# A change to a kernel

A Trainium2 kernel in raw Bass. Each change is traced through the code before it is run; then its result is given, and at the end why.

## The inputs

The reference program's inputs, by name, type and shape:

~~~text
L0_attn_x: float32 [8, 256, 128]
L0_attn_norm_w: float32 [128]
L0_attn_in_proj_w: float32 [772, 128]
L0_attn_conv_w: float32 [256, 4]
L0_attn_conv_b: float32 [256]
L0_attn_A_log: float32 [4]
L0_attn_D: float32 [4]
L0_attn_dt_bias: float32 [4]
L0_attn_out_proj_w: float32 [128, 256]
L0_ffn_norm_gamma: float32 [128]
L0_ffn_slot_norm_gamma: float32 [128]
L0_ffn_slot_embeds: float32 [8, 64, 128]
L0_ffn_w1: float32 [8, 128, 512]
L0_ffn_b1: float32 [8, 512]
L0_ffn_w2: float32 [8, 512, 128]
L0_ffn_b2: float32 [8, 128]
L0_c: float32 [8, 128]
L0_wmod: float32 [128, 768]
~~~

## The kernel

This version passes the check below. Parts that the changes do not touch are left out, as marked.

~~~python
import concourse.bass as bass
from concourse import mybir
from contextlib import ExitStack
def kernel_body(
    nc: bass.Bass,
    x: bass.AP,
    norm_w: bass.AP,
    in_proj_w: bass.AP,
    conv_w: bass.AP,
    conv_b: bass.AP,
    A_log: bass.AP,
    D: bass.AP,
# ... lines 13 to 24 left out
):
# ... lines 26 to 29 left out
    B, L, DM = x.shape
    H = A_log.shape[0]
# ... lines 32 to 34 left out
    E, S, _ = slot_embeds.shape
    HID = w1.shape[2]
    P = 128
    CT = DI // P
    NT = L // P
    SL = E * S
    MT = SL // P
    HC = HID // P
    BP = 2
    TP = BP * NT
    W = BP * L
# ... lines 46 to 54 left out
    with ctx:
        def sb(name, shape, dt=fp32):
            return ctx.enter_context(nc.sbuf_tensor(name, shape, dt))
        per_pass = {}
        def sem(name, count=1):
            per_pass[name] = count
            return name, [ctx.enter_context(nc.semaphore(f"{name}_{j}")) for j in range(2)]
        def wait(eng, s, j, it, k=None):
            name, sems = s
            n = per_pass[name]
            eng.wait_ge(sems[j], it * n + (n if k is None else k))
# ... lines 66 to 99 left out
        RB1, RB2 = 0, E * HC
# ... lines 101 to 103 left out
        VR = RSG + 1
        vec_nat = sb("vec_nat", [VR, P])
        vecT = sb("vecT", [P, VR])
# ... lines 107 to 113 left out
        slotsT = sb("slotsT", [P, E, B, S])
# ... lines 115 to 118 left out
        xin = two("xin", [P, TP, P])
# ... lines 120 to 126 left out
        xntok = two("xntok", [P, TP, P])
        xnT = two("xnT", [P, W])
# ... lines 129 to 133 left out
        dv = two("dv", [P, 8, TP * H])
# ... lines 135 to 140 left out
        xn2tok = two("xn2tok", [P, TP, P + 1])
# ... lines 142 to 146 left out
        dtx = [t[:, :, :].rearrange("p k t -> p (k t)").rearrange("p (t c) -> p t c", t=TP) for t in xcT]
        xn2T = CTr
        slots = [t[:, :].rearrange("p (m d) -> p m d", m=MT) for t in BT]
        bank = [ctx.enter_context(nc.psum_tensor(f"bank{i}", [P, 512], fp32)) for i in range(8)]
        s_c, s_vec, s_wmod, s_wmod_b, s_w, s_dt, s_wo, s_se, s_small = [
            ctx.enter_context(nc.semaphore(n))
# ... lines 153 to 156 left out
        s_act0 = ctx.enter_context(nc.semaphore("s_act0"))
# ... lines 158 to 166 left out
        basis_done = sem("basis_done", 2)
        xn_done = sem("xn_done")
        xnT_ps = sem("xnT_ps")
# ... lines 170 to 190 left out
        seg_done = sem("seg_done", 6)
# ... lines 192 to 214 left out
        slotsT_done = sem("slotsT_done", 2)
        STEPS = {"norm1": 2, "rest": 18}
        own_norm1 = sem("own_norm1", STEPS["norm1"])
        own_rest = sem("own_rest", STEPS["rest"])
        w1_sb = two("w1_sb", [P, HID])
        w2_sb = two("w2_sb", [P, HC, P])
# ... lines 221 to 226 stand in the diff
        gelu_done = sem("gelu_done", HC)
        s_rows_bc = ctx.enter_context(nc.semaphore("s_rows_bc"))
        eo_sum = ctx.enter_context(nc.semaphore("eo_sum"))
        eo_ps = ctx.enter_context(nc.semaphore("eo_ps"))
        eo_done = ctx.enter_context(nc.semaphore("eo_done"))
# ... lines 232 to 236 left out
        mod_dram = nc.dram_tensor("mod_dram", (B, 6 * P), fp32, kind="Internal").ap()
        PASSES = B // (2 * BP)
        EARLY = B - BP
        VV, NABS, EDT, U, U2, PP, DTH, WD = range(8)
        U4 = NABS
        POOL_VAR1, POOL_MS1, POOL_DT, POOL_BASIS, POOL_VAR, POOL_MS = 1, 2, 2, 13, 14, 16
        N_VEC, N_SMALL = 16 * 6, 16 * (3 + H)
# ... lines 244 to 255 left out
        def pipeline(eng, visits, once=()):
            todo = sorted([(turns[j + 2 * it], n, j, it) for n, (turns, _) in enumerate(visits)
                           for it in range(PASSES) for j in range(2)]
# ... lines 259 to 266 left out
        def tile_cols(t, n=P):
            return slice(t * n, t * n + n)
        block = ctx.enter_context(nc.Block())
        @block.sync
        def _(sp):
            x_v = x.rearrange("b (n p) d -> p (b n) d", p=P)
            out_v = out.rearrange("b (n p) d -> p (b n) d", p=P)
            def load_x(j, it):
                sp.dma_start(xin[j][:, :, :], x_v[:, bass.ds(it * 2 * TP + j * TP, TP), :]).then_inc(x_in[1][j], 16)
            sp.dma_start(c_nat[:, :], c).then_inc(s_c, 16)
            load_x(0, 0)
            sp.dma_start(w_nat[:, :, :],
                         in_proj_w[0:ROW_BLOCKS * P, :].rearrange("(n p) d -> p n d", p=P)).then_inc(s_w, 16)
            load_x(1, 0)
            sp.dma_start(wmod_sb[:, 2 * P:6 * P], wmod[:, 2 * P:6 * P]).then_inc(s_wmod_b, 16)
            sp.dma_start(convw[:, :, :], conv_w.rearrange("(c p) k -> p c k", p=P)).then_inc(s_small, 16)
            sp.dma_start(dtb_row[:, :],
                         dt_bias.rearrange("(o h) -> o h", o=1).broadcast_to((P, H))).then_inc(s_small, 16)
            sp.dma_start(expA_row[:, :],
                         A_log.rearrange("(o h) -> o h", o=1).broadcast_to((P, H))).then_inc(s_small, 16)
            for h in range(H):
                sp.dma_start(d_col[(h % 2) * HD:(h % 2 + 1) * HD, h // 2:h // 2 + 1],
                             D[h:h + 1].rearrange("(o h) -> o h", o=1).broadcast_to((HD, 1))).then_inc(s_small, 16)
            sp.dma_start(se_nat[:, :, :],
                         slot_embeds.rearrange("(n a) s d -> (a s) n d", a=P // S)).then_inc(s_se, 16)
            sp.dma_start(wo_nat[:, :], out_proj_w).then_inc(s_wo, 16)
            def load_mods(j, it):
                m0 = 2 if it == 0 else 0
                for bi in range(BP):
                    sp.dma_start(mods_bc[j][:, bi, m0:5, :].rearrange("p m d -> p (m d)"),
                                 mod_dram[bass.ds(it * 2 * BP + (j * BP + bi), 1), m0 * P:5 * P].broadcast_to((P, (5 - m0) * P))
                                 ).then_inc(mods_in[1][j], 16)
            sp.wait_ge(s_dve0, DVE_GATED)
            sp.dma_start(mod_dram, mod_rows[:, :, :].rearrange("b m d -> b (m d)")).then_inc(s_mod, 16)
            sp.wait_ge(s_mod, 16)
            for j in range(2):
                load_mods(j, 0)
            def next_x(j, it):
                if it == 0:
                    return
                wait_before(sp, basis_done, j, it)
                load_x(j, it)
            def next_mods(j, it):
                if it == 0:
                    return
                wait_before(sp, h2_done, j, it)
                load_mods(j, it)
            def send_parts(j, it):
                wait(sp, ksm_done, j, it)
                if j == 1 and it == 0:
                    sp.wait_ge(s_act0, ACT_RSM)
                wait_before(sp, y_ps, j, it)
                sp.dma_start(rsm[j][0:3, :, :], ksm[j][PART_ROW:PART_ROW + 3 * H, :]).then_inc(rsm_in[1][j], 16)
            pipeline(sp, [((4, 3, 2, 5), next_x), ((6, 7, 8, 9), next_mods), ((0, 1, 10, 11), send_parts)])
            def load_w1(j, it):
                sp.dma_start(w1_sb[j][:, :], w1[bass.ds(it * 2 + j, 1), :, :].rearrange("o d h -> d (o h)")
                             ).then_inc(w1_in[1][j], 16)
            def load_w2(j, it):
# ... lines 325 to 330 stand in the diff
                load_w2(j, 0)
            wait(sp, slotsT_done, 0, PASSES - 1)
            sp.dma_start(gate_bc, mod_dram[:, 5 * P:6 * P].rearrange("(o b) d -> o b d", o=1).broadcast_to((P, B, P))
                         ).then_inc(s_rows_bc, 16)
            for e in range(2):
                sp.dma_start(b2_bc[e * S:(e + 1) * S, :, :],
                             b2.rearrange("(o m e) d -> o e m d", o=1, e=2)[:, e, :, :].broadcast_to((S, MT, P))
                             ).then_inc(s_rows_bc, 16)
            for it in range(E // 2 - 1):
                for j in range(2):
                    wait(sp, hid_ps, j, it)
                    load_w1(j, it + 1)
                sp.wait_ge(eo_ps, 2 * (it + 1))
                for j in range(2):
                    load_w2(j, it + 1)
            for it in range(B // 2):
                for j in range(2):
                    for n in range(NT):
                        wait(sp, y_out, j, it, n + 1)
                        t = (it * 2 + j) * NT + n
                        sp.dma_start(out_v[:, bass.ds(t, 1), :], x1tok[:, bass.ds(t, 1), :]).then_inc(y_sent[1][j], 16)
            for j in range(2):
                wait(sp, y_sent, j, B // 2 - 1)
        @block.gpsimd
        def _(pool):
# ... lines 356 to 372 left out
            nc.gpsimd.tensor_tensor(blk[:, 0, :], ident[:, PART_ROW:PART_ROW + H],
                                    ident[:, PART_ROW + H:PART_ROW + 2 * H], ALU.add).then_inc(s_pool, 1)
            pool.wait_ge(s_pool, 15)
            nc.gpsimd.tensor_tensor(blk[:, 1, :], blk[:, 0, :],
                                    ident[:, PART_ROW + 2 * H:PART_ROW + 3 * H], ALU.add).then_inc(s_pool, 1)
            def slot_roots():
                pool.wait_ge(s_act0, ACT_SE)
# ... lines 380 to 382 left out
            def inverse_root(kind, done, at, ready, src, k, tiles):
                def visit(j, it):
                    wait(pool, done, j, it, k)
                    nc.gpsimd.tensor_scalar(root[j][:, tiles], src(j)[:, tiles],
                                            (LN_EPS, RMS_EPS, NORM_FLOOR ** 2 / DM)[kind], None,
                                            ALU.max if kind == 2 else ALU.add).then_inc(pool_own[1][j], 1)
                    wait(pool, pool_own, j, it, at)
                    nc.gpsimd.tensor_tensor(root[j][:, tiles], root[j][:, tiles], neg_half[:, tiles], ALU.pow
                                            ).then_inc(ready[1][j], 1)
# ... lines 392 to 396 left out
            def add_basis(j, it):
# ... lines 398 to 405 left out
                nc.gpsimd.tensor_tensor(basis[j][:, :, :], basis[j][:, :, :], xin[j][:, :, :], ALU.add
                                        ).then_inc(basis_done[1][j], 1)
            variances = lambda j: mv[j][:, :, 1]
            mean_squares = lambda j: ms[j][:, :]
            def gate_weights(j, it):
                if it == 0:
                    pool.wait_ge(s_act0, ACT_WO)
# ... lines 413 to 416 left out
                q.then_inc(basis_done[1][j], 1)
            def softplus(j, it):
# ... lines 419 to 432 left out
                nc.gpsimd.tensor_tensor(d[:, PP, :], d[:, PP, :], d[:, U4, :], ALU.mult).then_inc(pool_own[1][j], 1)
                wait(pool, pool_own, j, it, POOL_DT + 5)
                nc.gpsimd.tensor_tensor(d[:, PP, :], d[:, PP, :], d[:, EDT, :], ALU.add).then_inc(pool_own[1][j], 1)
                wait(pool, pool_own, j, it, POOL_DT + 6)
                nc.gpsimd.tensor_tensor(d[:, PP, :], d[:, PP, :], d[:, U4, :], ALU.mult).then_inc(pool_own[1][j], 1)
                wait(pool, pool_own, j, it, POOL_DT + 7)
                nc.gpsimd.tensor_tensor(d[:, PP, :], d[:, PP, :], d[:, DTH, :], ALU.add).then_inc(pool_own[1][j], 1)
                wait(pool, pool_own, j, it, POOL_DT + 8)
                nc.gpsimd.tensor_tensor(d[:, PP, :], d[:, PP, :], d[:, U, :], ALU.mult).then_inc(pool_own[1][j], 1)
                wait(pool, pool_own, j, it, POOL_DT + 9)
                nc.gpsimd.tensor_tensor(d[:, DTH, :], d[:, PP, :], d[:, VV, :], ALU.add).then_inc(pool_own[1][j], 1)
                if it == 0:
                    pool.wait_ge(s_act0, ACT_SMALL)
# ... lines 446 to 456 left out
            for j in range(2):
                wait(pool, slotsT_done, j, PASSES - 1)
            nc.gpsimd.memset(eo[:, :, :, P:P + 1], 1.0).then_inc(s_eo_ones, 1)
        @block.tensor
        def _(pe):
            def mm(o, lhsT, rhs, start=True, stop=True):
                return nc.tensor.matmul(o, lhsT, rhs, start=start, stop=stop)
            pe.wait_ge(s_pool, POOL_IDENT)
            pe.wait_ge(s_c, 16)
            nc.tensor.transpose(bank[0][:, P:P + B], c_nat[:, :], ident[0:B, 0:B]).then_inc(s_pe0, 1)
# ... lines 467 to 470 left out
            def first_mods(j):
# ... lines 472 to 476 left out
                nc.tensor.matmul(o[:, :, 1, :], one.broadcast_to((P, P)), one.unsqueeze(1).broadcast_to((P, BP, P)),
                                 start=False, stop=True, skip_group_check=True).then_inc(s_pe0, 1)
# ... lines 479 to 483 left out
            nc.tensor.transpose(bank[2][:, 2 * P:2 * P + H], dt_nat[:, :], ident[0:H, 0:H]).then_inc(s_pe0, 1)
# ... lines 485 to 499 left out
            def t_slot_embeds():
                pe.wait_ge(s_act0, ACT_SE_UNIT)
# ... lines 502 to 505 left out
            def t_xn(j, it):
                wait(pe, xn_done, j, it)
                wait_before(pe, comb_done, j, it)
                if j == 1 and it == 0:
                    pe.wait_ge(s_act0, ACT_WO)
                for t in range(TP):
                    q = nc.tensor.transpose(bank[4 * j + 3][:, tile_cols(t)], xntok[j][:, t, 0:P], ident[:, :])
                q.then_inc(xnT_ps[1][j], 1)
            def t_xn2(bi):
                def visit(j, it):
                    wait(pe, xn2_done, j, it, bi + 1)
                    for n in range(NT):
                        q = nc.tensor.transpose(bank[4 * j + bi][:, L + n * P:L + (n + 1) * P],
                                                xn2tok[j][:, bi * NT + n, 0:P], ident[:, :])
                    q.then_inc(xn2T_ps[1][j], 1)
                return visit
            def project1(j, it):
                b0, b1, b2, b3 = bank[4 * j:4 * j + 4]
                wait(pe, xnT_done, j, it)
                if it == 0:
                    pe.wait_ge(s_act0, (ACT_WIN, ACT_SN)[j])
# ... lines 527 to 530 left out
                mm(b0[:, :], winT[:, X0:X0 + P], xnT[j][:, :]).then_inc(proj_ps[1][j], 1)
                mm(b1[:, :], winT[:, X0 + P:X0 + 2 * P], xnT[j][:, :]).then_inc(proj_ps[1][j], 1)
                wait_before(pe, slotsT_done, j, it)
                mm(b2[:, :], winT[:, B0:B0 + P], xnT[j][:, :]).then_inc(proj_ps[1][j], 1)
            def project2(j, it):
                wait(pe, nabs_done, j, it)
                mm(bank[4 * j + 3][:, :], winT[:, C0:C0 + P], xnT[j][:, :]).then_inc(proj_ps[1][j], 1)
                wait(pe, xbc_done, j, it, 3)
                mm(bank[4 * j + 2][:, :], winT[:, Z0:Z0 + P], xnT[j][:, :]).then_inc(z_ps[1][j], 1)
            def project3(j, it):
                wait(pe, xbc_done, j, it, 4)
                mm(bank[4 * j + 3][:, :], winT[:, Z0 + P:Z0 + 2 * P], xnT[j][:, :]).then_inc(z_ps[1][j], 1)
            def scores(j, it):
                wait(pe, xbc_done, j, it)
                for bi in range(BP):
# ... lines 546 to 549 left out
                    mm(o[:, L:L + P], BT[j][:, t0 + P:t0 + L], CTr[j][:, t0 + P:t0 + L]).then_inc(g_ps[1][j], 1)
            def running_sums(j, it):
# ... lines 552 to 554 left out
                mm(o[:, 0:TP * H], causal[:, :], dv[j][:, WD, :], stop=False)
                w4 = dv[j][:, WD, :].rearrange("p (b n h) -> p b n h", b=BP, n=NT)
                o4 = o[:, 0:TP * H].rearrange("p (b n h) -> p b n h", b=BP, n=NT)
                mm(o4[:, :, 1, :], ones_sq[:, :], w4[:, :, 0, :], start=False).then_inc(cum_ps[1][j], 1)
            def part_rows(j, it):
                wait(pe, parts_done, j, it)
                o = bank[4 * j + 2][:, :].bitcast(bf16)
                for t in range(TP):
                    q = nc.tensor.transpose(o[:, tile_cols(t)], Q[j][:, t, :], ident_b[:, :])
                q.then_inc(parts_ps[1][j], 1)
            def t_xh(j, it):
                for bi in range(BP):
                    wait(pe, g_done, j, it, bi + 1)
                    wait(pe, silu_done, j, it, 4)
                    for n in range(NT):
                        for k in range(CT):
                            t = bi * NT + n
                            q = nc.tensor.transpose(bank[4 * j + bi][:, tile_cols(n * CT + k)],
                                                    xhT[j][:, k, tile_cols(t)], ident[:, :])
                    q.then_inc(xht_ps[1][j], 1)
            def segment(f):
                def visit(j, it):
# ... lines 577 to 583 left out
                    if f >= 2:
                        wait(pe, seg_done, j, it, f - 1)
                    if g < 2:
                        mm(o[:, :], ksm[j][:, bi * L:bi * L + P],
                           rsm[j][:, 2 * g:2 * g + 2, bi * L:(bi + 1) * L], stop=False)
                        mm(o[:, :].rearrange("p (h t) -> p h t", h=2)[:, :, 0:P], ident_b[:, :],
                           future[:, :].unsqueeze(1).broadcast_to((P, 2, P)), start=False).then_inc(seg_ps[1][j], 1)
                    else:
                        mm(o[:, :], ksm[j][:, bi * L + P:bi * L + L],
                           rsm[j][:, :, bi * L + P:(bi + 1) * L], stop=False)
                        mm(o[:, :].rearrange("p (h t) -> p h t", h=H), ident_b[:, :],
                           future[:, :].unsqueeze(1).broadcast_to((P, H, P)), start=False).then_inc(seg_ps[1][j], 1)
                return visit
            def y_of(bi):
                def visit(j, it):
                    wait(pe, dtx_done, j, it, bi + 1)
                    if it == 0:
                        pe.wait_ge(s_act0, ACT_SMALL)
                    for k in range(CT):
                        nc.tensor.matmul(bank[4 * j + bi][:, k * L:(k + 1) * L], diag_d[:, k, :],
                                         xhT[j][:, k, bi * L:(bi + 1) * L], start=k == 0, stop=False,
                                         skip_group_check=True)
                    wait(pe, m_done, j, it, 3 * bi + 3)
                    for g in range(NT):
                        for h in range(H):
                            o = bank[4 * j + bi][(h % 2) * HD:(h % 2 + 1) * HD, (h // 2) * L:(h // 2 + 1) * L]
                            if g == 0:
                                s = seg_m[j][:, h // 2, (h % 2) * L:(h % 2 + 1) * L]
                            else:
                                o, s = o[:, P:L], seg_m[j][:, 2, tile_cols(h)]
                            q = nc.tensor.matmul(o, dtx[j][:, bi * NT + g, h * HD:(h + 1) * HD], s, start=False,
                                                 stop=g == NT - 1, skip_group_check=True)
                    q.then_inc(y_ps[1][j], 1)
                return visit
            def project_out(bi):
                def visit(j, it):
                    wait(pe, yg_done, j, it, bi + 1)
                    wait(pe, basis_done, j, it)
                    for n in range(NT):
                        t = bi * NT + n
                        for k in range(CT):
                            q = mm(bank[4 * j + bi][:, tile_cols(n)], xhT[j][:, k, tile_cols(t)], wo_gated[j][:, bi, k, :],
                                   start=k == 0, stop=k == CT - 1)
                    q.then_inc(o_ps[1][j], 1)
# ... lines 628 to 630 left out
            def by_slot(j, bi, n):
                return bank[4 * j + (0, 2)[bi] + n]
            def logits(bi):
                def visit(j, it):
                    wait(pe, xn2T_done, j, it, bi + 1)
                    if bi:
# ... lines 637 to 642 stand in the diff
                return visit
            def t_logits(bi):
                def visit(j, it):
                    if bi:
                        wait(pe, slotsT_done, j, it, bi)
                    else:
                        wait(pe, xn2T_done, j, it, 2)
                    wait(pe, lt_done, j, it, 2 * bi + 2)
                    for m in range(MT):
                        o = by_slot(j, bi, m // 2)
                        for n in range(NT):
                            at = (m % 2) * L + n * P
                            q = nc.tensor.matmul(o[:, at:at + P], lt_sb[j][:, n, tile_cols(m)], ident[:, :],
                                                 is_transpose=True, start=at == 0, stop=at == 512 - P,
                                                 skip_group_check=True)
                        if m % 2:
                            q.then_inc(ls_ps[1][j], 1)
                return visit
            def shifts(bi):
                def visit(j, it):
                    wait(pe, rshift_done, j, it, bi + 1)
                    wait(pe, cshift_done, j, it, bi + 1)
                    for n in range(NT):
                        for m in range(MT):
                            q = nc.tensor.matmul(by_token(j, bi, n)[:, tile_cols(m)],
                                                 cshift[j][:, m:m + 1].broadcast_to((P, P)), neg_ident[:, :],
                                                 start=False, stop=True, skip_group_check=True)
                        q.then_inc(shift_ps[1][j], 1)
                    for m2 in range(2):
                        for n in range(NT):
                            q = nc.tensor.matmul(by_slot(j, bi, m2)[:, :].rearrange("p (m t) -> p m t", m=2)[:, :, tile_cols(n)],
                                                 rshift[j][:, n:n + 1].broadcast_to((P, P)),
                                                 neg_ident[:, :].unsqueeze(1).broadcast_to((P, 2, P)),
                                                 start=False, stop=True, skip_group_check=True)
                        q.then_inc(shift_ps[1][j], 1)
                return visit
            def fill_slots(bi):
                def visit(j, it):
                    wait(pe, disp_done, j, it, 2 * bi + 2)
                    for m in range(MT):
                        o = by_token(j, bi, m // 2)[:, (m % 2) * (P + 1):(m % 2 + 1) * (P + 1)]
                        for n in range(NT):
                            q = mm(o, e_disp[j][:, n, tile_cols(m)], xn2tok[j][:, bi * NT + n, :],
                                   start=n == 0, stop=n == NT - 1)
                        if m % 2:
                            q.then_inc(slots_ps[1][j], 1)
                return visit
            def t_slots(bi):
                def visit(j, it):
                    wait(pe, slots_done, j, it, bi + 1)
                    wait(pe, comb_done, j, it, 2 * bi + 2)
                    for m in range(MT):
                        q = nc.tensor.transpose(bank[4 * j + 2][:, tile_cols(m)], slots[j][:, m, :], ident[:, :])
                    q.then_inc(slotsT_ps[1][j], 1)
                return visit
            visits = [((2, 7, 61, 64), t_xn), ((4, 9, 65, 68), project1), ((6, 11, 66, 70), project2),
# ... lines 699 to 701 left out
                      ((24, 32, 84, 92), y_of(0)), ((27, 33, 87, 93), segment(4)), ((29, 34, 88, 94), segment(5)),
                      ((30, 36, 90, 96), project_out(0)), ((35, 38, 95, 98), y_of(1)),
                      ((37, 39, 97, 99), project_out(1)), ((40, 44, 100, 103), t_xn2(0)),
                      ((41, 45, 101, 105), logits(0)), ((42, 47, 102, 106), t_xn2(1)),
                      ((43, 48, 104, 108), t_logits(0)), ((46, 50, 107, 110), shifts(0)),
                      ((49, 52, 109, 113), fill_slots(0)), ((51, 54, 111, 115), logits(1)),
# ... lines 708 to 713 stand in the diff
                wait(pe, w1_in, 0, 0)
                for k in range(HC):
                    nc.tensor.matmul(bank[k][:, 0:EARLY * S], w1_sb[0][:, tile_cols(k)],
# ... lines 717 to 729 stand in the diff
                        else:
# ... lines 731 to 737 stand in the diff
                for g in range(2):
                    o = bank[4 + 2 * (it % 2) + g]
                    for k in range(HC):
                        if g == 0:
                            for j in range(2):
                                wait(pe, w2_in, j, it)
                                wait(pe, gelu_done, j, it, k + 1)
                        for b in range(4):
                            for j in range(2):
                                at = (4 * g + b) * S
                                q = nc.tensor.matmul(o[j * S:(j + 1) * S, tile_cols(b)],
                                                     act_h[j][k // 2][:, k % 2, at:at + S], w2_sb[j][:, k, :],
                                                     start=k == 0 and b == 0, stop=k == HC - 1,
                                                     skip_group_check=True)
# ... lines 752 to 755 left out
            def combine(b):
                j, it = b % 2, b // 2
                for n in range(NT):
                    for m in range(MT):
                        q = mm(bank[2 * j + n][:, 0:P + 1], combT[:, b, m, tile_cols(n)], eo[:, b, m, :],
# ... lines 761 to 763 left out
            for b in range(B):
# ... lines 765 to 769 left out
        def _(act):
            A = nc.scalar.activation
# ... lines 772 to 774 left out
            A(cs_t[:, :], cT[:, :], ACT.Tanh, scale=0.5).then_inc(s_act0, 1)
            act.dma_start(dt_nat[:, :], in_proj_w[DT0:ROWS, :]).then_inc(s_dt, 16)
            vecs = [
                (RB1, E * HC, b1.rearrange("e (c p) -> (e c) p", p=P)),
# ... lines 779 to 786 left out
            def rsm_rows(j):
                act.wait_ge(s_pool, POOL_ALL)
                return A(rsm[j][:, :, :], blk[:, 1, :].unsqueeze(2).broadcast_to((P, H, W)), ACT.Copy)
            rsm_rows(0)
            def slot_squares():
                act.wait_ge(s_se, 16)
                for m in range(MT):
                    A(se_sq[:, :], se_nat[:, m, :], ACT.Square, scale=float(DM) ** -0.5,
                      accum_out=se_ss[:, m:m + 1]).then_inc(s_act0, 1)
                    act.wait_ge(s_act0, ACT_SE - MT + m + 1)
            def scale_win():
                act.wait_ge(s_dve0, DVE_VEC)
                act.wait_ge(s_pe0, PE_W)
                w = vecT[:, RNW:RNW + 1]
                A(winT[:, 0:512], bank[1][:, :], ACT.Identity, scale=w).then_inc(s_act0, 1)
                A(winT[:, 512:ROWS], bank[2][:, 0:ROWS - 512], ACT.Identity, scale=w).then_inc(s_act0, 1)
            def unit_slots():
                act.wait_ge(s_pool, POOL_SE)
                for m in range(MT):
                    q = A(se_nat[:, m, :], se_nat[:, m, :], ACT.Identity, scale=se_r[:, m:m + 1])
                q.then_inc(s_act0, 1)
            def copy_wo():
                act.wait_ge(s_pe0, PE_WO)
                A(woT[:, :, :], bank[7][:, 0:CT * P].rearrange("p (k d) -> p k d", k=CT), ACT.Copy).then_inc(s_act0, 1)
            def copy_sn():
                act.wait_ge(s_dve0, DVE_G)
                act.wait_ge(s_pe0, PE_SE)
                A(snT[:, :], bank[4][:, :], ACT.Identity, scale=g_all[:, :]).then_inc(s_act0, 1)
            def small_rows():
                act.wait_ge(s_small, N_SMALL)
                A(expA_t[:, :], expA_row[:, :], ACT.Exp)
                for k in range(CT):
                    q = A(diag_d[:, k, :], ident[:, :], ACT.Identity, scale=d_col[:, k:k + 1])
                q.then_inc(s_act0, 1)
            def mods(j, it, bi):
                return bass.ds(it * 2 * BP + j * BP + bi, 1)
            def squares(j, unused, tiles):
                for t in tiles:
                    q = A(unused[:, t, 0:P], hh[j][:, t, :], ACT.Square, scale=float(DM) ** -0.5,
                          accum_out=ms[j][:, t:t + 1])
                return q
            def mean_squares1(j, it):
                wait(act, h_done, j, it)
                squares(j, xntok[j], range(TP)).then_inc(ms_done[1][j], 1)
            def mean_squares2(bi):
                def visit(j, it):
                    wait(act, h2_done, j, it, bi + 1)
                    squares(j, xn2tok[j], range(bi * NT, (bi + 1) * NT)).then_inc(ms2_done[1][j], 1)
                return visit
            def copy_xnT(j, it):
                wait(act, xnT_ps, j, it)
                A(xnT[j][:, :], bank[4 * j + 3][:, :], ACT.Copy).then_inc(xnT_done[1][j], 1)
            def copy_xn2T(bi):
                def visit(j, it):
                    wait(act, xn2T_ps, j, it, bi + 1)
                    A(xn2T[j][:, bi * L:(bi + 1) * L], bank[4 * j + bi][:, L:2 * L], ACT.Copy
                      ).then_inc(xn2T_done[1][j], 1)
                return visit
            def first_tap(j, it):
                for k in range(CT):
                    wait(act, proj_ps, j, it, k + 2)
                    A(xcT[j][:, k, :], bank[4 * j + k][:, :], ACT.Identity, bias=vecT[:, RCB + k:RCB + k + 1],
                      scale=convw[:, k, TAPS - 1:TAPS]).then_inc(xbc_done[1][j], 1)
                wait(act, proj_ps, j, it, 4)
                A(BT[j][:, :], bank[4 * j + 2][:, :], ACT.Copy).then_inc(xbc_done[1][j], 1)
            def exp_dt(j, it):
                wait(act, nabs_done, j, it)
                A(dv[j][:, EDT, :], dv[j][:, NABS, :], ACT.Exp).then_inc(edt_done[1][j], 1)
            def copy_c(j, it):
                wait(act, proj_ps, j, it, 5)
                A(CTr[j][:, :], bank[4 * j + 3][:, :], ACT.Copy).then_inc(xbc_done[1][j], 1)
            def silu_z(k):
                def visit(j, it):
                    wait(act, z_ps, j, it, k + 1)
                    A(zsT[j][:, k, :], bank[4 * j + 2 + k][:, :], ACT.Silu).then_inc(silu_done[1][j], 1)
                return visit
            def silu_x(k):
                def visit(j, it):
                    wait(act, conv_done, j, it, k + 1)
                    A(xhT[j][:, k, :], xcT[j][:, k, :], ACT.Silu).then_inc(silu_done[1][j], 1)
                return visit
            def copy_scores(j, it):
                for bi in range(BP):
                    wait(act, g_ps, j, it, bi + 1)
                    A(gm[j][:, bi, :, :].rearrange("p n t -> p (n t)"), bank[4 * j + bi][:, 0:3 * P], ACT.Copy
                      ).then_inc(g_done[1][j], 1)
            def copy_parts(j, it):
                wait(act, parts_ps, j, it)
                A(ksm[j][:, :], bank[4 * j + 2][:, :].bitcast(bf16)[:, 0:W], ACT.Copy).then_inc(ksm_done[1][j], 1)
            def decay(f):
                def visit(j, it):
                    wait(act, seg_ps, j, it, f + 1)
                    if f >= 3:
                        wait(act, m_done, j, it, f - 2)
                    A(seg_e[j][:, f % 3, :], bank[4 * j + 2 + f % 2][:, :], ACT.Exp).then_inc(seg_done[1][j], 1)
                return visit
            def copy_logits(bi):
                def visit(j, it):
                    for n in range(NT):
                        wait(act, lt_ps, j, it, 2 * bi + n + 1)
                        A(lt_sb[j][:, n, :], bank[4 * j + (2, 0)[bi] + n][:, :], ACT.Copy).then_inc(lt_done[1][j], 1)
                return visit
            def exps(bi):
                def visit(j, it):
                    for n in range(NT):
                        wait(act, shift_ps, j, it, 4 * bi + n + 1)
                        A(e_disp[j][:, n, :], bank[4 * j + (2, 0)[bi] + n][:, :], ACT.Exp).then_inc(disp_done[1][j], 1)
                    for m2 in range(2):
                        wait(act, shift_ps, j, it, 4 * bi + NT + m2 + 1)
                        A(combT[:, mods(j, it, bi), 2 * m2:2 * m2 + 2, :].rearrange("p b m t -> p (b m t)"),
                          bank[4 * j + (0, 2)[bi] + m2][:, :], ACT.Exp).then_inc(comb_done[1][j], 1)
                return visit
            def copy_slotsT(bi):
                def visit(j, it):
                    wait(act, slotsT_ps, j, it, bi + 1)
                    A(slotsT[:, :, mods(j, it, bi), :].rearrange("p e b s -> p e (b s)"),
# ... lines 903 to 908 stand in the diff
                      ((21, 29, 75, 83), copy_scores), ((23, 31, 77, 85), copy_parts), ((27, 33, 81, 87), decay(0)),
                      ((28, 34, 82, 88), decay(1)), ((30, 35, 84, 89), decay(2)), ((32, 38, 86, 92), decay(3)),
                      ((36, 39, 90, 93), decay(4)), ((37, 40, 91, 94), decay(5)),
                      ((41, 42, 95, 98), mean_squares2(0)), ((43, 47, 96, 101), mean_squares2(1)),
                      ((44, 48, 97, 102), copy_xn2T(0)), ((45, 49, 99, 103), copy_logits(0)),
                      ((46, 50, 100, 104), copy_xn2T(1)), ((51, 52, 105, 106), exps(0)),
# ... lines 915 to 929 stand in the diff
        def _(dve):
            V = nc.vector
            n0 = [0]
            def step0(q):
                n0[0] += 1
                q.then_inc(s_dve0, 1)
                dve.wait_ge(s_dve0, n0[0])
            dve.wait_ge(s_pe0, PE_C)
            step0(V.tensor_copy(cT[:, :], bank[0][:, P:P + B]))
            assert n0[0] == DVE_C
            dve.wait_ge(s_act0, ACT_TANH)
# ... lines 941 to 949 left out
            def x1_tile(j, it, t, n=1):
                return x1tok[:, bass.ds(it * 2 * TP + (j * TP + t), n), :]
            def layer_input(layer, j, it, t):
                if layer == 0:
                    return xin[j][:, t, :]
# ... lines 955 to 962 left out
            def statistics1(j, it):
                wait(dve, x_in, j, it)
                statistics_of(j, it, 0, range(TP), own_norm1, var_done)
            def statistics2(bi):
                def visit(j, it):
                    statistics_of(j, it, 1, range(bi * NT, (bi + 1) * NT), own_rest, var2_done)
                    wait(dve, var2_done, j, it, bi + 1)
                    wait(dve, mods_in, j, it)
                    centre(j, it, 1, [bi], own_rest)
                return visit
            def vectors():
                dve.wait_ge(s_pe0, PE_VEC)
                step0(V.tensor_copy(vecT[:, :], bank[0][:, 0:VR]))
                assert n0[0] == DVE_VEC
                step0(V.tensor_tensor(g_all[:, :], vecT[:, RG:RG + 1], vecT[:, RSG:RSG + 1], ALU.mult))
# ... lines 978 to 984 left out
            def rows_of_mods():
                dve.wait_ge(s_pe0, PE_ROWS)
                for g, o in ((0, bank[7]), (1, bank[4])):
                    q = V.tensor_copy(mod_rows[:, 3 * g:3 * g + 3, :], o[0:B, 0:3 * P].rearrange("b (m d) -> b m d", m=3))
# ... lines 989 to 1022 left out
                def visit(j, it):
                    wait(dve, var_root_done, j, it, bi + 1)
                    modulation(j, it, 1, [bi]).then_inc(h2_done[1][j], 1)
                return visit
            def unit1(j, it):
                wait(dve, root_done, j, it, 2)
                V.tensor_tensor(xntok[j][:, :, :], hh[j][:, :, :], root[j][:, :].unsqueeze(2).broadcast_to((P, TP, P)),
                                ALU.mult).then_inc(xn_done[1][j], 1)
            def unit2(bi):
                def visit(j, it):
                    wait(dve, ms_root_done, j, it, bi + 1)
                    V.tensor_tensor(xn2tok[j][:, of_batch(bi), 0:P], hh[j][:, of_batch(bi), :],
                                    root[j][:, of_batch(bi)].unsqueeze(2).broadcast_to((P, NT, P)), ALU.mult
                                    ).then_inc(xn2_done[1][j], 1)
                return visit
            def dt_in(j, it):
                wait(dve, proj_ps, j, it, 1)
                d = dv[j]
                step(j, it, V.tensor_tensor(d[:, VV, :].rearrange("p (t h) -> p t h", h=H),
                                            bank[4 * j + 3][:, 0:TP * H].rearrange("p (t h) -> p t h", h=H),
                                            dtb_row[:, :].unsqueeze(1).broadcast_to((P, TP, H)), ALU.add))
                V.scalar_tensor_tensor(d[:, NABS, :], d[:, VV, :], -1.0, d[:, VV, :], ALU.mult, ALU.min
                                       ).then_inc(nabs_done[1][j], 1)
            def softplus_steps(j, it):
                wait(dve, edt_done, j, it)
                d = dv[j]
# ... lines 1049 to 1076 left out
                            chains[n] = None
                            continue
                        if q is not None:
                            done[j][name] = done[j][name] % per_pass[name] + 1
                            last[n] = done[j][name]
                            q.then_inc(sems[j], 1)
# ... lines 1083 to 1089 stand in the diff
                step(j, it, V.tensor_tensor(r, cum, part(0), ALU.subtract))
                step(j, it, V.tensor_copy(part(1), r))
                step(j, it, V.tensor_tensor(r, r, part(1), ALU.subtract))
                V.tensor_copy(part(2), r).then_inc(parts_done[1][j], 1)
            def dt_times_x(j, it):
                for bi in range(BP):
                    wait(dve, xht_ps, j, it, bi + 1)
                    V.tensor_tensor(
                        dtx[j][:, bi * NT:(bi + 1) * NT, :].rearrange("p t (h d) -> p (t h) d", h=H),
                        bank[4 * j + bi][:, :].rearrange("p (g d) -> p g d", d=HD),
                        dv[j][:, DTH, bi * NT * H:(bi + 1) * NT * H].unsqueeze(2).broadcast_to((P, NT * H, HD)),
                        ALU.mult).then_inc(dtx_done[1][j], 1)
            def weigh(f):
                def visit(j, it):
                    bi, g = divmod(f, 3)
                    wait(dve, seg_done, j, it, f + 1)
                    if f >= 3:
                        wait(dve, y_ps, j, it, 1)
                    if g < 2:
                        n, s = 2, gm[j][:, bi, 0:2, :].rearrange("p n t -> p (n t)")
                    else:
                        n, s = H, gm[j][:, bi, 2, :]
                    w = 512 // n
                    V.tensor_tensor(seg_m[j][:, g, :].rearrange("p (h t) -> p h t", h=n),
                                    seg_e[j][:, g, :].rearrange("p (h t) -> p h t", h=n),
                                    s.unsqueeze(1).broadcast_to((P, n, w)), ALU.mult).then_inc(m_done[1][j], 1)
                return visit
            def gate(bi):
                def visit(j, it):
                    wait(dve, y_ps, j, it, bi + 1)
                    v = (slice(None), slice(None), slice(bi * L, (bi + 1) * L))
                    V.tensor_tensor(xhT[j][v], bank[4 * j + bi][:, :].rearrange("p (k t) -> p k t", k=CT), zsT[j][v],
                                    ALU.mult).then_inc(yg_done[1][j], 1)
                return visit
            def x1(bi):
                def visit(j, it):
                    wait(dve, basis_done, j, it, 1)
                    wait(dve, o_ps, j, it, bi + 1)
                    step(j, it, V.tensor_tensor(x1_tile(j, it, bi * NT, NT),
                                                bank[4 * j + bi][:, 0:L].rearrange("p (t d) -> p t d", t=NT),
                                                basis[j][:, of_batch(bi), :], ALU.add))
                return visit
            def token_max(bi):
                def visit(j, it):
                    wait(dve, lt_done, j, it, 2 * bi + 2)
                    with nc.allow_low_precision("the shift of a softmax"):
                        V.reduce_max(rshift[j][:, :], lt_sb[j][:, :, :], AX.X).then_inc(rshift_done[1][j], 1)
                return visit
            def slot_max(bi):
                def visit(j, it):
                    for m2 in range(2):
                        wait(dve, ls_ps, j, it, 2 * bi + m2 + 1)
                        with nc.allow_low_precision("the shift of a softmax"):
                            q = V.reduce_max(cshift[j][:, 2 * m2:2 * m2 + 2],
                                             bank[4 * j + (0, 2)[bi] + m2][:, :].rearrange("p (m t) -> p m t", m=2), AX.X)
                    q.then_inc(cshift_done[1][j], 1)
                return visit
            def norm_slots(bi):
                def visit(j, it):
                    ps = [bank[4 * j + (2, 0)[bi] + m2][:, 0:2 * (P + 1)].rearrange("p (m d) -> p m d", m=2) for m2 in range(2)]
                    for m2 in range(2):
                        wait(dve, slots_ps, j, it, 2 * bi + m2 + 1)
                        q = V.reciprocal(rcs[j][:, 2 * m2:2 * m2 + 2], ps[m2][:, :, P])
                    step(j, it, q)
                    for m2 in range(2):
                        q = V.tensor_tensor(slots[j][:, 2 * m2:2 * m2 + 2, :], ps[m2][:, :, 0:P],
                                            rcs[j][:, 2 * m2:2 * m2 + 2].unsqueeze(2).broadcast_to((P, 2, P)), ALU.mult)
                    q.then_inc(slots_done[1][j], 1)
# ... lines 1158 to 1209 left out
~~~

## The check

Each version is built for the chip and then run in the instruction-level simulator with its race detector on. The run must end, and the outputs must be finite and agree with the reference within bounds. A version can fail by a data race, a semaphore race, a deadlock, NaN or inf, wrong values, a read of memory that it has not written, or a refusal by the build. The simulator fills memory that was never written with NaN and refuses most reads of bytes that still belong to an earlier tile.

## Change 1, to the kernel above

~~~diff
--- before.py
+++ after.py
@@ -221,6 +221,12 @@
         act_h = [zsT[0], zsT[1]], [xcT[0], xcT[1]]
         gate_bc = seg_e[0][:, 0:2, :].rearrange("p a (b d) -> p (a b) d", d=P)
         b2_bc = seg_e[0][:, 2, :].rearrange("p (m d) -> p m d", d=P)
+        AHEAD, AHEAD_B = 2, B // 2
+        w1_ahead = [t[:, :, :].rearrange("p t d -> p (t d)") for t in xntok]
+        pre = [t[:, :, :].rearrange("p t d -> p (t d)") for t in xin], [t[:, :] for t in xnT]
+        w1_ahead_in = sem("w1_ahead_in", 16)
+        pre_ps = sem("pre_ps", HC // 2)
+        pre_done = sem("pre_done", HC // 2)
         w1_in = sem("w1_in", 16)
         w2_in = sem("w2_in", 16)
         hid_ps = sem("hid_ps", HC)
@@ -325,6 +331,10 @@
                 sp.dma_start(w2_sb[j][:, :, :],
                              w2[bass.ds(it * 2 + j, 1), :, :].rearrange("o (c p) d -> p (o c) d", p=P)
                              ).then_inc(w2_in[1][j], 16)
+            for j in range(2):
+                wait(sp, xnT_ps, j, PASSES - 1)
+                sp.dma_start(w1_ahead[j], w1[AHEAD + j:AHEAD + j + 1, :, :].rearrange("o d h -> d (o h)")
+                             ).then_inc(w1_ahead_in[1][j], 16)
             for j in range(2):
                 load_w1(j, 0)
             for j in range(2):
@@ -637,6 +647,8 @@
                         wait(pe, comb_done, j, it, 2)
                     else:
                         wait(pe, seg_done, j, it)
+                        if it == PASSES - 1:
+                            wait(pe, pre_done, j, 0)
                     for n in range(NT):
                         mm(by_token(j, bi, n)[:, :], xn2T[j][:, tile_cols(bi * NT + n)],
                            snT[:, :]).then_inc(lt_ps[1][j], 1)
@@ -708,6 +720,18 @@
                       ((53, 56, 112, 116), t_slots(0)), ((55, 58, 114, 118), t_logits(1)),
                       ((57, 60, 117, 120), shifts(1)), ((59, 63, 119, 121), fill_slots(1)),
                       ((62, 67, 122, 123), t_slots(1))]
+            def ahead_hidden(j):
+                def visit():
+                    wait(pe, seg_done, j, PASSES - 1)
+                    for i in range(2):
+                        wait(pe, slotsT_done, i, 0)
+                    wait(pe, w1_ahead_in, j, 0)
+                    for k in range(HC):
+                        q = mm(bank[4 * j + 2 + k // 2][:, tile_cols(k % 2, AHEAD_B * S)], w1_ahead[j][:, tile_cols(k)],
+                               slotsT[:, AHEAD + j, 0:AHEAD_B, :].rearrange("p b s -> p (b s)"))
+                        if k % 2:
+                            q.then_inc(pre_ps[1][j], 1)
+                return visit
             def early_hidden():
                 wait(pe, slotsT_done, 0, PASSES - 1)
                 wait(pe, slotsT_done, 1, 0)
@@ -717,13 +741,14 @@
                                      slotsT[:, 0, 0:EARLY, :].rearrange("p b s -> p (b s)"),
                                      start=True, stop=False, skip_group_check=True)
             pipeline(pe, visits, once=[(0, lambda: first_mods(1)), (1, mod_products), (3, t_wo), (5, t_slot_embeds),
-                                       (124, early_hidden)])
+                                       (100.5, ahead_hidden(0)), (104.5, ahead_hidden(1)), (124, early_hidden)])
             for j in range(2):
                 wait(pe, slotsT_done, j, PASSES - 1)
             def hidden(it):
                 for j in range(2):
                     wait(pe, w1_in, j, it)
-                    b0 = EARLY if it == 0 and j == 0 else 0
+                    e = it * 2 + j
+                    b0 = EARLY if e == 0 else AHEAD_B if e in (AHEAD, AHEAD + 1) else 0
                     for k in range(HC):
                         if j == 0:
                             wait_before(pe, gelu_done, 1, it)
@@ -731,7 +756,7 @@
                             wait(pe, gelu_done, 0, it, k + 1)
                         nc.tensor.matmul(bank[k][:, b0 * S:], w1_sb[j][:, tile_cols(k)],
                                          slotsT[:, it * 2 + j, b0:, :].rearrange("p b s -> p (b s)"),
-                                         start=b0 == 0, stop=True, skip_group_check=True).then_inc(hid_ps[1][j], 1)
+                                         start=e > 0, stop=True, skip_group_check=True).then_inc(hid_ps[1][j], 1)
             def outputs(it):
                 if it >= 2:
                     pe.wait_ge(eo_done, 2 * (it - 1))
@@ -903,6 +928,14 @@
                       bank[4 * j + 2][:, :].rearrange("p (e s) -> p e s", e=E),
                       ACT.Identity, scale=vecT[:, RG:RG + 1]).then_inc(slotsT_done[1][j], 1)
                 return visit
+            def copy_ahead(j):
+                def visit():
+                    for n in range(HC // 2):
+                        wait(act, pre_ps, j, 0, n + 1)
+                        if j == 0:
+                            wait(act, basis_done, n, PASSES - 1)
+                        A(pre[j][n], bank[4 * j + 2 + n][:, :], ACT.Copy).then_inc(pre_done[1][j], 1)
+                return visit
             visits = [((0, 6, 53, 56), mean_squares1), ((3, 12, 61, 65), copy_xnT), ((7, 14, 63, 68), exp_dt),
                       ((8, 15, 64, 69), first_tap), ((9, 17, 66, 73), copy_c), ((16, 22, 70, 76), silu_z(0)),
                       ((18, 24, 71, 78), silu_z(1)), ((19, 25, 72, 79), silu_x(0)), ((20, 26, 74, 80), silu_x(1)),
@@ -915,15 +948,21 @@
                       ((54, 57, 107, 109), copy_logits(1)), ((55, 58, 108, 110), copy_slotsT(0)),
                       ((59, 60, 111, 112), exps(1)), ((62, 67, 113, 114), copy_slotsT(1))]
             pipeline(act, visits, once=[(1, scale_win), (2, slot_squares), (4, unit_slots), (5, small_rows),
-                                        (10, copy_wo), (11, copy_sn), (13, lambda: rsm_rows(1).then_inc(s_act0, 1))])
+                                        (10, copy_wo), (11, copy_sn), (13, lambda: rsm_rows(1).then_inc(s_act0, 1)),
+                                        (97.5, copy_ahead(0)), (101.5, copy_ahead(1))])
             def gelus(it):
                 for j in range(2):
+                    e = it * 2 + j
+                    b1_of = [vecT[:, RB1 + e * HC + k:RB1 + e * HC + k + 1] for k in range(HC)]
                     for k in range(HC):
-                        wait(act, hid_ps, j, it, k + 1)
+                        o, at = act_h[j][k // 2][:, k % 2, :], 0
                         if it:
                             act.wait_ge(eo_ps, 2 * it)
-                        A(act_h[j][k // 2][:, k % 2, :], bank[k][:, :], ACT.Gelu,
-                          bias=vecT[:, bass.ds(it * 2 * HC + (RB1 + j * HC + k), 1)]).then_inc(gelu_done[1][j], 1)
+                        if e in (AHEAD, AHEAD + 1):
+                            at = AHEAD_B * S
+                            A(o[:, 0:at], pre[j][k // 2][:, tile_cols(k % 2, at)], ACT.Gelu, bias=b1_of[k])
+                        wait(act, hid_ps, j, it, k + 1)
+                        A(o[:, at:], bank[k][:, at:], ACT.Gelu, bias=b1_of[k]).then_inc(gelu_done[1][j], 1)
             for it in range(E // 2):
                 gelus(it)
         @block.vector
@@ -1083,7 +1122,7 @@
             def parts(j, it):
                 wait(dve, cum_ps, j, it)
                 cum = bank[4 * j + 2][:, 0:TP * H].rearrange("p (t h) -> p t h", h=H)
-                r = dv[j][:, PP, :].rearrange("p (t h) -> p t h", h=H)
+                r = bank[4 * j + 2][:, TP * H:2 * TP * H].rearrange("p (t h) -> p t h", h=H)
                 def part(i):
                     return Q[j][:, :, PART_ROW + i * H:PART_ROW + (i + 1) * H]
                 step(j, it, V.tensor_copy(part(0), cum))
~~~

### Trace

1. The hunks, in order.
 - Setup: `w1_ahead` views `xntok[0..1]`, and `pre` views `xin[0..1]` and `xnT[0..1]`. New semaphore pairs are `w1_ahead_in` (16), `pre_ps` (2) and `pre_done` (2).
 - SP: two DMAs of `w1[2+j]` into `xntok[j]`, after `xnT_ps`.
 - PE `logits(0)`: waits for `pre_done` in the last pass.
 - PE `ahead_hidden(j)`: four matmuls into banks 4j+2 and 4j+3, at turns 100.5 and 104.5.
 - PE `hidden`: `b0` is 4 for experts 2 and 3, with `start=e > 0`.
 - ACT `copy_ahead(j)`: banks 4j+2 and 4j+3 into `pre[j]`, at turns 97.5 and 101.5.
 - ACT `gelus`: a first half from `pre`, a second half from the bank, static bias slices, and the `eo_ps` wait placed first.
 - DVE `parts`: scratch `r` moves from `dv[:, PP]` to bank 4j+2.

2. Sizes. `rsm` rows of width W fill 512 columns with BP=2, so L=256, NT=2, TP=4. `hidden` writes banks 0..3 and `outputs` writes banks 4..7, so HC=4 and HID=512. `outputs` covers 4g+b for g<2 and b<4, and two experts share 128 partitions, so B=8, S=64, E=8 and PASSES=2. `2 * TP * H` is 32 with H=4. AHEAD_B=4, and 4*S=256 columns.

3. Are batches 0..3 in `slotsT` when `ahead_hidden` reads them? `mods` gives it*4+j*2+bi, so pass 0 of both j covers batches 0..3. `wait(pe, slotsT_done, i, 0)` waits for 2 on each i, which is every write of pass 0. Pass 1 writes batches 4..7, which are other columns. This is ordered.

4. Is `xntok[j]` free for the DMA? In pass 1 the ACT squares write it, then `unit1` writes it and signals `xn_done`, then `t_xn` reads it. The last transpose raises `xnT_ps`. `wait(sp, xnT_ps, j, 1)` needs 2. Matmuls complete in program order, as the Trainium skill's TensorE page states, so that increment covers all four transposes. The second-norm path uses `xn2tok`. Source and destination are both [128, 512] fp32, so no cast arises. PE waits for all 16 of `w1_ahead_in`, the full count of one DMA on its own semaphore.

5. Banks 4j+2 and 4j+3 before the ahead matmuls: are they still read? Their last use in pass 1 is `decay(4)` from 4j+2 and `decay(5)` from 4j+3. `wait(pe, seg_done, j, PASSES - 1)` needs 12, so both reads are complete. For j=0 the last segment is turn 88 and for j=1 it is 94. The visits between then and 100.5 or 104.5 that use this pair's banks (`y_of`, `project_out`, `t_xn2`) address 4j+bi, banks 0,1 or 4,5. Matmuls k=0,1 fill columns 0:256 and 256:512 of one bank, and k=2,3 fill the next. The second `start` clears bits only, and nothing accumulates onto the first half.

6. PE against ACT in one bank: `pre_ps` rises after k=1 and ACT then reads 4j+2 while PE writes 4j+3. The second rise, after k=3, frees 4j+3 for reading. The next PE writer is `logits(0)` at turn 101 (j=0) or 105 (j=1), right after the ahead turn. It now waits for `pre_done` = 2, raised by both ACT reads. No bank collision.

7. Does ACT overwrite live data in `xin`? `copy_ahead(0)` writes `xin[0]` and `xin[1]`. It waits for `basis_done[n]` = 1*2+2 = 4, so `add_basis` of pass 1 is complete on each n. The DVE readers of `xin` feed `hh` and `h_done`, on which ACT waited in `mean_squares1`. Both loads of `xin` precede those reads, and `next_x` has no third load.

8. `copy_ahead(1)` writes `xnT[0]` and `xnT[1]` without an extra wait. Readers are `project1..3` on PE. `pre_ps[1]` comes from a matmul at turn 104.5, after all projections of both j in PE order, and matmuls complete in that order. ACT's own earlier `copy_xnT` is ordered by way of PE. Closed.

9. Deadlock through the new turns? ACT at 97.5 needs PE 100.5. ACT 97 is `copy_xn2T(0)` for (0,1), which already needs PE 100. So everything up to PE 100 is independent of ACT after 97. PE 100.5 adds only `seg_done` (ACT 91), old `slotsT_done` and an SP load. SP's last `send_parts` needs `ksm_done` (ACT 85), and `xnT_ps` is raised at PE 61 and 64. `basis_done` in full on both j is already needed by `project_out(0)`, PE 90 and 96. No cycle for j=0.

10. ACT at 101.5 needs PE 104.5. PE 101 needs `pre_done[0]` from ACT 97.5. PE 103 needs `xn2_done` (1,1) bi 0, whose squares are ACT 98. PE 104 needs `lt_done` (ACT 99) and `xn2T_done` 2 (ACT 100). ACT 100 needs PE 102, and ACT 101 needs `h2_done` from DVE. Nothing up to PE 104.5 in the printed waits needs ACT 102 or later. The body that merges `once` in `pipeline` is left out. The turns are keys sorted with `sorted`, and fractions sort there; nothing printed indexes by turn.

11. `hidden` for experts 2 and 3: `bank[k][:, 256:]` takes `slotsT[:, e, 4:, :]`, 256 columns on both sides. Does `start=e > 0` change anything for other experts? Expert 0 keeps start False after `early_hidden`, whose start cleared the bank, so columns 384:512 have clear bits and are overwritten. Experts 1..7 used start True before too. The start at e=2 clears only bits, and the waits on `gelu_done` remain in front of the bank's reuse.

12. `gelus`: for e=2, k=3 it reads `pre[0][1][:, 256:512]`, written from bank 3 columns 256:512, which k=3 filled. The slot order (b s) matches `o[:, 0:256]`. For e=3 `pre[1]` is `xnT`. `bank[k][:, 256:]` is then exactly what `hidden` wrote. Bias index RB1+e*HC+k equals the former it*8+j*4+k.

13. Is the same-engine read of `pre` ordered? ACT wrote it and raised `pre_done`. PE waited on it in `logits(0)` and later raised `hid_ps` and `eo_ps`, on which ACT waits before e=2. The overwrite of `act_h` waits for `eo_ps` ≥ 2*it before the first half too, so `outputs(it-1)` has finished reading. The old code needed both waits before its first write as well, so swapping them adds no cycle. The half without a semaphore precedes a signalled half on strict-FIFO ScalarE, and the increment on the later one stands after it; PE waits on that increment.

14. `parts`: is `r` legal in PSUM? It is fp32, columns 16:32 of bank 4j+2. Each subtraction has one PSUM input (`cum` or `r`) with `part(i)` in SBUF, except that `r` is also the output. The Trainium skill's PSUM page allows one PSUM tensor input and 4-byte writes. `r` is written before its first read, and `step` stands between dependent operations. `cum` at 0:16 is untouched.

15. Could PE or ACT touch bank 4j+2 while `r` lives there? `cum` was already read there with no signal before `parts_done`, and `part_rows` waits for `parts_done` before its transposes. Those overwrite `r` after its last read. The head of `running_sums`, which protects the bank against `silu_z(0)`, is left out. It protects `cum` itself in that bank, and `r` starts only after `cum_ps`. `PP` is no longer used as scratch there, and its softplus users are unaffected.

16. Weighing. All new accesses have a writer, a wait and a matching layout. The riskiest is the reuse of banks 4j+2 and 4j+3 between `decay(5)` and `logits(0)`, closed by `wait(pe, seg_done, j, PASSES - 1)` and `wait(pe, pre_done, j, 0)`. What remains is unprinted: other views of `xin`, `xnT` or `xntok`, and the merge in `pipeline`. The forecast is a pass.

Verdict before the run: it passes the check (chance of passing: 87 in 100).

### Result

The version passed the check.

## Why change 1 passed

A near version deadlocked:

~~~text
DeadlockException: Deadlock detected!
simulate(): machine quiescent with 37 timeline(s) still parked — deadlock:
  core 0 I-103: parked on SemWait { wait: SyncWait { sync_type: semaphore, id: 224, ant_name: Some("slotsT_done_0"), wait_mode: sem_ge_imm, wait_value: Some(4), wait_reg: None }, receive_overhead_ns: 0 }
  core 0 I-1076: parked on SemWait { wait: SyncWait { sync_type: semaphore, id: 234, ant_name: Some("pre_done_0"), wait_mode: sem_ge_imm, wait_value: Some(2), wait_reg: None }, receive_overhead_ns: 29 }
[cut]
~~~

From that version to this one:

~~~diff
--- before.py
+++ after.py
@@ -742,5 +742,5 @@
                                      start=True, stop=False, skip_group_check=True)
             pipeline(pe, visits, once=[(0, lambda: first_mods(1)), (1, mod_products), (3, t_wo), (5, t_slot_embeds),
-                                       (104.5, ahead_hidden(0)), (107.5, ahead_hidden(1)), (124, early_hidden)])
+                                       (100.5, ahead_hidden(0)), (104.5, ahead_hidden(1)), (124, early_hidden)])
             for j in range(2):
                 wait(pe, slotsT_done, j, PASSES - 1)
@@ -950,5 +950,5 @@
             pipeline(act, visits, once=[(1, scale_win), (2, slot_squares), (4, unit_slots), (5, small_rows),
                                         (10, copy_wo), (11, copy_sn), (13, lambda: rsm_rows(1).then_inc(s_act0, 1)),
-                                        (97.5, copy_ahead(0)), (100.5, copy_ahead(1))])
+                                        (97.5, copy_ahead(0)), (101.5, copy_ahead(1))])
             def gelus(it):
                 for j in range(2):
~~~

The easiest break was the order inside TensorE's own stream. `logits(0)` has turns `(41, 45, 101, 105)`, so its last-pass visits are PE 101 for j=0 and PE 105 for j=1. There it executes `wait(pe, pre_done, j, 0)`, which asks for 2. `pre_done` is raised only by `copy_ahead(j)` on ACT, which first waits for `pre_ps`, and only `ahead_hidden(j)` on PE raises that. So `ahead_hidden(j)` must be issued before the visit that waits. The line `(100.5, ahead_hidden(0)), (104.5, ahead_hidden(1))` puts each ahead of its `logits(0)`.

The near version had 104.5 and 107.5, behind 101 and 105. PE stopped at 101 for an increment that depended on its own work at 104.5. The message shows this: I-1076 is parked on `pre_done_0` with value 2. I-103, parked on `slotsT_done_0` at 4, is likely SP's or Pool's wait for the last pass, a consequence. The 107.5 entry has the same fault for j=1, masked by the first stop. The rule comes from the code: an engine's stream cannot pass its own wait. The ACT entry moved from 100.5 to 101.5 does not bear on this first stop; whether it alone would break is not run.

On a chip. No chip run of this version is shown, and a pass in the simulator leaves that open.

The trace in hindsight. The forecast was right. Steps 6, 9 and 10 decided it: step 6 put the ahead turn before `logits(0)` at 101 and 105, and steps 9 and 10 followed the waits across ACT and PE to show no cycle. The near version breaks exactly that order. Step 10 relied on the left-out body of `pipeline` merging fractional turns; the pass settles that for this check. Step 15 relied on the left-out head of `running_sums`, and step 8 on `project3`, whose turns are left out. The race-free run settles both for the simulator only.

To carry over. When work is inserted into a turn-ordered engine stream and a later visit on that engine waits for another engine's answer to it, check that each inserted turn precedes the visit that waits, for both values of j. Then check that the other engine can reach its answering turn without later work from the first.
